# A change to a kernel

A Trainium2 kernel in raw Bass. Each change is traced through the code before it is run; then its result is given, and at the end why.

## The inputs

From the reference program:

~~~python
kernel_name = 'mk_conv_preact_d1_conv_nchw2048_r2_a66e94'
_drawn_inputs = setup_inputs
def setup_inputs(seed: int=0):
    np.random.seed(seed)
    _w = jnp.asarray
    def _rec_inputs():
        import jax
        import jax.numpy as jnp
        _gk = jax.random.key(seed)
        x = -9.26e-05 + 0.9999 * jax.random.normal(jax.random.fold_in(_gk, 1), (4, 1024, 48, 48), jnp.float32)
        return x
    x = _rec_inputs()
    def _L0_conv_setup():
        import jax, jax.numpy as jnp
        import numpy as np
        N, C, H, WD = (4, 1024, 48, 48)
        KH = 9
        key = jax.random.key(seed)
        k1, k2, k3 = jax.random.split(key, 3)
        fea = jax.random.normal(k1, (N, C, H, WD), dtype=jnp.float32)
        W = jax.random.normal(k2, (C, C, KH, 1), dtype=jnp.float32) * 0.01
        b = jax.random.normal(k3, (C,), dtype=jnp.float32) * 0.01
        return {'fea': fea, 'W': W, 'b': b}
    _L0_conv_all = _L0_conv_setup()
    _L0_conv_in = {k: v for k, v in _L0_conv_all.items() if k in ('W', 'b')}
    del _L0_conv_all
    return {'x': x, 'L0_conv_W': _L0_conv_in['W'], 'L0_conv_b': _L0_conv_in['b']}
def setup_inputs(seed=0):
    import zlib
    import numpy as np
    out = dict(_drawn_inputs(seed))
    spreads = {}
    factors = {'L0_conv_b': 8.0}
    for name, (base, spread) in spreads.items():
        noise = np.random.default_rng([zlib.crc32(name.encode()), seed]).standard_normal(out[name].shape)
        drawn = base * np.exp(spread * noise) if base else spread * noise
        out[name] = jnp.asarray(drawn.astype(out[name].dtype))
    for name, factor in factors.items():
        out[name] = (out[name] * factor).astype(out[name].dtype)
    return out
~~~

## The kernel

This version passes the check below. Lines that stand in the diff are not repeated here, as marked.

~~~python
from contextlib import ExitStack
import numpy as np
import concourse.bass as bass
from concourse import mybir
from concourse.alu_op_type import AluOpType as ALU
F32 = mybir.dt.float32
# ... lines 7 to 32 stand in the diff
        def sem(name):
# ... lines 34 to 76 stand in the diff
        spread_ready = sem("spread_ready")
# ... lines 78 to 396 stand in the diff
~~~

## The check

Each version is built for the chip and then run in the instruction-level simulator with its race detector on. The run must end, and the outputs must be finite and agree with the reference within bounds. A version can fail by a data race, a semaphore race, a deadlock, NaN or inf, wrong values, a read of memory that it has not written, or a refusal by the build. The simulator fills memory that was never written with NaN and refuses most reads of bytes that still belong to an earlier tile.

## Change 1, to the kernel above

~~~diff
--- before.py
+++ after.py
@@ -7,26 +7,52 @@
 F32R = mybir.dt.float32r
 ACT = mybir.ActivationFunctionType
 P = 128
-SLOTS = 8
+K = 8
+C = 1024
+H = 48
+NI = 4
+CHUNKS = 3
+Q = 64
+HALF = 512
+PIECE = 256
+PIECES = 4
 GN_GROUP = 32
+NG = C // GN_GROUP
 GN_EPS = 1e-5
-STAT_CHUNKS = 4
-DVE_LO = 3
-WAVE = 5
 BN_DIM = 6
-def build(nc, x_rows, w_t, bias, down_rows, out_rows):
-    H, _, row_elems = x_rows.shape
-    K = w_t.shape[0]
-    C = w_t.shape[2]
-    NI = 4
-    COLS = row_elems // K
-    WIDTH = COLS // NI
-    GROUPS = H // SLOTS
-    STEPS = 2 * (H - 1)
-    TC = K // STAT_CHUNKS
-    LAST = GROUPS - 1
-    assert GROUPS % 2 == 0 and K == SLOTS
-    assert H % SLOTS == 0 and STEPS % 2 == 0 and C == K * P and 2 * COLS <= 512
+TILE_PAIRS = 12
+TILES = 6
+COL_CHUNKS = 4
+LAST_CHUNKS = 8
+A_SLOTS = 6
+A_OWN = 4
+Y_SLOTS = 4
+X_SLOTS = 4
+ROWS = H - 1
+STEPS = CHUNKS * ROWS * 2
+G = STEPS // 2
+V_POOL = 5
+MEMBERS = ((0, 1), (2, 0), (1, 2))
+TAKEN = (0, 2, 1)
+HOMES = ((3, 1), (2, 0), (1, 2))
+SLOTS = 4
+UNITS = ((0, 0), (0, 1), (1, 0), (1, 1), (2, 0), (3, 0), (4, 0), (5, 0), (6, 0), (7, 0),
+         (2, 1), (3, 1), (4, 1), (5, 1), (6, 1), (7, 1))
+TURN_AFTER = {2: (1, 2), 4: (1, 3), 12: (0, 0), 14: (0, 1)}
+def steps_of(g):
+    lower, upper = MEMBERS[g % 3]
+    t = {(2 * g) % 3: 2 * g, (2 * g + 1) % 3: 2 * g + 1}
+    return ((lower, t[lower] // 3), (upper, t[upper] // 3))
+def is_up(step):
+    return step >= ROWS
+def row_of(step):
+    return 2 * ROWS - 1 - step if is_up(step) else step + 1
+def maker(chunk, row):
+    if row == 0:
+        return (0, chunk) if chunk < 2 else (1, 1)
+    g = (3 * (row - 1) + chunk) // 2
+    return g + 2, MEMBERS[g % 3].index(chunk)
+def build(nc, x_seq, w_t, bias, down_seq, out_seq):
     with ExitStack() as ctx:
         def sb(name, shape, dt=F32):
             return ctx.enter_context(nc.sbuf_tensor(name, shape, dt))
@@ -34,43 +60,80 @@
             return ctx.enter_context(nc.semaphore(name))
         w_hi = sb("w_hi", [P, K, C], F32R)
         w_lo = sb("w_lo", [P, K, C], F32R)
-        carry = sb("carry", [P, 2, K, 2, COLS], F32R)
-        xn = sb("xn", [P, 2, K * COLS])
-        x_ring = sb("x_ring", [P, SLOTS, K * COLS])
-        d_ring = sb("d_ring", [P, SLOTS, K * COLS])
-        work = sb("work", [P, K * COLS])
-        summed = sb("summed", [P, 2, COLS])
-        bias_sb = sb("bias_sb", [P, K])
+        st_hi = sb("st_hi", [P, K, SLOTS, Q], F32R)
+        st_lo = sb("st_lo", [P, K, SLOTS, Q], F32R)
+        area = [sb(f"area{a}", [P, TILE_PAIRS * C]) for a in range(2)]
+        a_ring = sb("a_ring", [P, A_OWN * C])
+        bias_sb = sb("bias_sb", [P, C])
+        bn = sb("bn", [P, NG, TILES * BN_DIM])
+        ident = sb("ident", [P, P])
         group_avg = sb("group_avg", [P, P])
-        moments = sb("moments", [P, K * NI, 2])
-        delta = sb("delta", [P, K * NI])
-        spread = sb("spread", [P, K * NI])
-        gn_mean = sb("gn_mean", [P, K * NI])
-        gn_var = sb("gn_var", [P, K * NI])
-        gn_root = sb("gn_root", [P, K * NI])
-        gn_std = sb("gn_std", [P, K * NI])
-        gn_rstd = sb("gn_rstd", [P, K * NI])
+        ones = sb("ones", [P, P])
+        block_a = sb("block_a", [P, Q])
+        block_b = sb("block_b", [P, Q])
+        moments = sb("moments", [P, NG, 2])
+        delta = sb("delta", [P, NG])
+        spread = sb("spread", [P, NG])
+        gn_mean = sb("gn_mean", [P, NG])
+        gn_var = sb("gn_var", [P, NG])
+        gn_root = sb("gn_root", [P, NG])
+        gn_std = sb("gn_std", [P, NG])
+        gn_rstd = sb("gn_rstd", [P, NG])
         eps = sb("eps", [P, 1])
         table_probe = sb("table_probe", [P, 1])
-        bank = [ctx.enter_context(nc.psum_tensor(f"bank{m}", [P, 512], F32)) for m in range(K)]
-        bn = work[:, 0:K * NI * GROUPS * BN_DIM].rearrange("p (c s) -> p c s", c=K * NI)
-        act_part = work[:, :].rearrange("p (m c) -> p m c", m=K)
-        def tile(ring, slot, k):
-            return ring[:, slot, k * COLS:(k + 1) * COLS]
-        w_raw = [d_ring[:, k + 1, 0:C] for k in range(K - 1)] + [xn[:, 0, 0:C]]
-        def by_image(ap):
-            return ap.rearrange("p (n w) -> p n w", w=WIDTH)
-        def spread_over_width(table, k):
-            return table[:, k * NI:(k + 1) * NI].unsqueeze(2).broadcast_to([P, NI, WIDTH])
-        stat_loaded = [[sem(f"stat_loaded{a}_{c}") for c in range(STAT_CHUNKS)] for a in range(2)]
-        last_loaded = [sem(f"last_loaded{k}") for k in range(K)]
+        bank = [ctx.enter_context(nc.psum_tensor(f"bank{b}", [P, HALF], F32)) for b in range(8)]
+        stat_tile = [a[:, :].rearrange("p (j e) -> p j e", j=TILE_PAIRS) for a in area]
+        w_raw = [area[0][:, k * C:(k + 1) * C] for k in range(K)]
+        def late(i):
+            return area[1][:, i * C:(i + 1) * C]
+        y_tile = [late(i) for i in range(Y_SLOTS)]
+        x_tile = [late(Y_SLOTS + i) for i in range(X_SLOTS)]
+        summed = late(Y_SLOTS + X_SLOTS)
+        a_tile = [a_ring[:, i * C:(i + 1) * C] for i in range(A_OWN)]
+        a_tile += [late(Y_SLOTS + X_SLOTS + 1 + i) for i in range(A_SLOTS - A_OWN)]
+        first_x = late(Y_SLOTS + X_SLOTS + 1 + A_SLOTS - A_OWN)
+        def acc(g, half):
+            return bank[2 * (g % 2) + half]
+        def turned(yt, m):
+            return bank[4 + 2 * (yt % 2) + m // 4][:, (m % 4) * P:(m % 4 + 1) * P]
+        def turned_piece(yt, j, lo, hi):
+            b = bank[4 + 2 * (yt % 2) + j // 2]
+            v = b[:, (j % 2) * PIECE:(j % 2 + 1) * PIECE].rearrange("p (m s c) -> p m s c", m=2, s=2)
+            return v[:, :, lo:hi, :]
+        def cols(j):
+            return slice(j * PIECE, (j + 1) * PIECE)
+        def home(st, yt, j):
+            if yt < 2:
+                return st[:, 2 * j:2 * j + 2, (0, 2)[yt]:(2, 3)[yt], :]
+            lower, upper = HOMES[(yt - 2) % 3]
+            if lower < upper:
+                return st[:, 2 * j:2 * j + 2, lower:upper + 1, :]
+            return st[:, 2 * j:2 * j + 2, lower:(upper - 1 if upper else None):upper - lower, :]
+        def halves(yt):
+            return (1, 2) if yt == 1 else (0, 2)
+        def stationary(st, g, k):
+            first = TAKEN[g % 3]
+            return st[:, k, first:first + 2, :].rearrange("p s c -> p (s c)")
+        def per_group(tile):
+            return tile.rearrange("p (i e) -> p i e", e=GN_GROUP)
+        def table(t):
+            return t[:, :].unsqueeze(2).broadcast_to([P, NG, GN_GROUP])
+        stat_loaded = [[sem(f"stat_loaded{a}_{c}") for c in range(COL_CHUNKS)] for a in range(2)]
+        last_loaded = [sem(f"last_loaded{c}") for c in range(LAST_CHUNKS)]
+        first_loaded = [sem(f"first_loaded{i}") for i in range(2)]
         bias_loaded = sem("bias_loaded")
         w_loaded = [sem(f"w_loaded{k}") for k in range(K)]
+        a_loaded = [sem(f"a_loaded{i}") for i in range(A_SLOTS)]
+        x_loaded = [sem(f"x_loaded{i}") for i in range(X_SLOTS)]
+        d_stored = [sem(f"d_stored{i}") for i in range(Y_SLOTS)]
+        out_stored = [sem(f"out_stored{i}") for i in range(X_SLOTS)]
         w_hi_ready = sem("w_hi_ready")
         w_lo_ready = sem("w_lo_ready")
         w_lo_rest_ready = sem("w_lo_rest_ready")
         stats_done = sem("stats_done")
         const_ready = sem("const_ready")
+        mask_step = sem("mask_step")
+        mask_ready = sem("mask_ready")
         bn_step = sem("bn_step")
         moments_ready = sem("moments_ready")
         mean_summed = sem("mean_summed")
@@ -78,319 +141,338 @@
         var_summed = sem("var_summed")
         std_ready = sem("std_ready")
         gn_ready = sem("gn_ready")
-        x_loaded = [sem(f"x_loaded{j}") for j in range(SLOTS)]
-        d_loaded = [sem(f"d_loaded{j}") for j in range(SLOTS)]
-        d_stored = [sem(f"d_stored{j}") for j in range(SLOTS)]
-        out_stored = [sem(f"out_stored{j}") for j in range(SLOTS)]
+        p1_ready = sem("p1_ready")
+        first_centred = sem("first_centred")
         centred = sem("centred")
         xn_ready = sem("xn_ready")
-        psum_ready = sem("psum_ready")
-        act_ready = sem("act_ready")
+        acc_ready = sem("acc_ready")
         sum_ready = sem("sum_ready")
-        row_ready = sem("row_ready")
+        y_ready = sem("y_ready")
+        t_ready = sem("t_ready")
         hi_ready = sem("hi_ready")
-        carry_ready = sem("carry_ready")
+        lo_ready = sem("lo_ready")
         out_ready = sem("out_ready")
+        def y_count(g, j):
+            return PIECES * (g + 1) + j + 1
+        def t_count(yt, j):
+            return PIECES * yt + j + 1
+        downs = [[not is_up(s) for _, s in steps_of(g)] for g in range(G)]
+        stored_rows = {0: (0, 1), 1: (1,)}
+        for g in range(G):
+            stored_rows[g + 2] = tuple(i for i in range(2) if downs[g][i] and row_of(steps_of(g)[i][1]) < H - 1)
+        d_count, so_far = {}, [0] * Y_SLOTS
+        for yt in range(G + 2):
+            so_far[yt % Y_SLOTS] += 16 * len(stored_rows[yt])
+            d_count[yt] = so_far[yt % Y_SLOTS]
+        made_out = {}
+        for g in range(G):
+            made_out[g] = tuple(i for i in range(2) if not downs[g][i] or row_of(steps_of(g)[i][1]) == H - 1)
+        outs = [g for g in range(G) if made_out[g]]
+        norms = [g for g in range(G) if any(downs[g])]
+        assert outs[0] == 69 and all(len(made_out[g]) == 2 for g in outs) and norms == list(range(71))
+        def load_step(g):
+            made = [maker(c, row_of(s))[0] - 2 for c, s in steps_of(g) if is_up(s)]
+            return max([g - A_SLOTS] + [m + 1 for m in made])
+        def seq(chunk, row):
+            return CHUNKS * row + chunk
+        def half(tile, i):
+            return tile[i * Q:(i + 1) * Q, :]
         block = ctx.enter_context(nc.Block())
         @block.sync
         def _(sp):
-            for g in range(LAST):
-                area = g % 2
-                ring = (d_ring, x_ring)[area]
-                h0 = H - SLOTS * (g + 1)
-                for c in range(STAT_CHUNKS):
-                    if g >= 2:
-                        sp.wait_ge(stats_done, (g - 2) * STAT_CHUNKS + c + 1)
-                    cols = slice(c * TC * COLS, (c + 1) * TC * COLS)
-                    sp.dma_start(ring[:, :, cols],
-                                 x_rows[h0:h0 + SLOTS, :, cols].rearrange("h p e -> p h e")
-                                 ).then_inc(stat_loaded[area][c], 16)
-            for k in range(K):
-                if k % TC == 0:
-                    sp.wait_ge(stats_done, (LAST - 2) * STAT_CHUNKS + k // TC + 1)
-                cols = slice(k * COLS, (k + 1) * COLS)
-                sp.dma_start(x_ring[:, :, cols], x_rows[0:SLOTS, :, cols].rearrange("h p e -> p h e")
-                             ).then_inc(last_loaded[k], 16)
-            sp.wait_ge(stats_done, LAST * STAT_CHUNKS)
+            def load_addend(g):
+                for i, (c, s) in enumerate(steps_of(g)):
+                    if is_up(s):
+                        yt = maker(c, row_of(s))[0]
+                        sp.wait_ge(d_stored[yt % Y_SLOTS], d_count[yt])
+                        rows = down_seq[seq(c, row_of(s)), :, :]
+                    else:
+                        rows = x_seq[seq(c, row_of(s)), :, :]
+                    sp.dma_start(half(a_tile[g % A_SLOTS], i), rows).then_inc(a_loaded[g % A_SLOTS], 16)
+            def stat_source(i, lo, hi):
+                j0 = 2 * TILE_PAIRS * i
+                return x_seq[j0:j0 + 2 * TILE_PAIRS, :, lo:hi].rearrange("(j t) q e -> (t q) j e", t=2)
+            for i in range(TILES - 1):
+                for c in range(COL_CHUNKS):
+                    if i >= 2:
+                        sp.wait_ge(stats_done, (i - 2) * COL_CHUNKS + c + 1)
+                    lo, hi = c * C // COL_CHUNKS, (c + 1) * C // COL_CHUNKS
+                    sp.dma_start(stat_tile[i % 2][:, :, lo:hi], stat_source(i, lo, hi)
+                                 ).then_inc(stat_loaded[i % 2][c], 16)
+            for g in range(A_OWN):
+                load_addend(g)
+            for c in range(LAST_CHUNKS):
+                if c % 2 == 0:
+                    sp.wait_ge(stats_done, (TILES - 3) * COL_CHUNKS + c // 2 + 1)
+                lo, hi = c * C // LAST_CHUNKS, (c + 1) * C // LAST_CHUNKS
+                sp.dma_start(stat_tile[1][:, :, lo:hi], stat_source(TILES - 1, lo, hi)).then_inc(last_loaded[c], 16)
+            sp.wait_ge(stats_done, (TILES - 1) * COL_CHUNKS)
             for k in range(K):
                 sp.dma_start(w_raw[k], w_t[k]).then_inc(w_loaded[k], 16)
-            def down_row(g, j):
-                h = SLOTS * g + j
-                sp.wait_ge(xn_ready, K * h)
-                sp.dma_start(x_ring[:, j, :], x_rows[bass.ds(h + SLOTS, 1), :, :].rearrange("o p e -> p (o e)")
-                             ).then_inc(x_loaded[j], 16)
-                sp.wait_ge(row_ready, K * h + K)
-                sp.dma_start(down_rows[bass.ds(h, 1), :, :].rearrange("o p e -> p (o e)"), d_ring[:, j, :]
-                             ).then_inc(d_stored[j], 16)
-            sp.wait_ge(row_ready, K)
-            with sp.Fori(0, GROUPS - 1) as g:
-                for j in range(SLOTS):
-                    down_row(g, j)
-            def up_row(back, j, load_x, load_d):
-                done = SLOTS * back + SLOTS - j
-                h = (back * -SLOTS) + (H - SLOTS + j)
-                sp.wait_ge(out_ready, K * done)
-                sp.dma_start(out_rows[bass.ds(h, 1), :, :].rearrange("o p e -> p (o e)"), x_ring[:, j, :]
-                             ).then_inc(out_stored[j], 16)
-                if load_d:
-                    sp.wait_ge(d_stored[j], 16 * (GROUPS - 1))
-                    sp.dma_start(d_ring[:, j, :],
-                                 down_rows[bass.ds(h - SLOTS, 1), :, :].rearrange("o p e -> p (o e)")
-                                 ).then_inc(d_loaded[j], 16)
-                if load_x:
-                    above = (j + 1) % SLOTS
-                    stored = back + 1 if j < SLOTS - 1 else back
-                    sp.wait_ge(out_stored[above], 16 * stored)
-                    sp.dma_start(x_ring[:, above, :],
-                                 x_rows[bass.ds(h + 1 - SLOTS, 1), :, :].rearrange("o p e -> p (o e)")
-                                 ).then_inc(x_loaded[above], 16)
-            for j in reversed(range(SLOTS)):
-                up_row(0, j, j < SLOTS - 1, True)
-            with sp.Fori(1, GROUPS - 1) as back:
-                for j in reversed(range(SLOTS)):
-                    up_row(back, j, True, True)
-            for j in reversed(range(1, SLOTS)):
-                up_row(GROUPS - 1, j, j == SLOTS - 1, False)
-            for k in range(K):
-                sp.wait_ge(out_ready, K * (H - 1) + k + 1)
-                sp.dma_start(out_rows[0, :, k * COLS:(k + 1) * COLS], tile(x_ring, 0, k)).then_inc(out_stored[0], 16)
-            sp.wait_ge(out_stored[0], 16 * (GROUPS - 1 + K))
-            for j in range(1, SLOTS):
-                sp.wait_ge(out_stored[j], 16 * GROUPS)
+            sp.wait_ge(stats_done, (TILES - 1) * COL_CHUNKS + LAST_CHUNKS)
+            for i, (yt, c) in enumerate(((0, 0), (0, 1), (1, 0), (1, 2))):
+                dst = y_tile[0] if yt == 0 else first_x
+                sp.dma_start(half(dst, i % 2), x_seq[c, :, :]).then_inc(first_loaded[yt], 16)
+            for g in range(A_OWN, A_SLOTS):
+                load_addend(g)
+            sp.wait_ge(y_ready, PIECES)
+            for i, c in enumerate((0, 1)):
+                sp.dma_start(down_seq[c, :, :], half(y_tile[0], i)).then_inc(d_stored[0], 16)
+            sp.wait_ge(p1_ready, 1)
+            sp.dma_start(down_seq[2, :, :], half(y_tile[1], 1)).then_inc(d_stored[1], 16)
+            def store_out(g):
+                sp.wait_ge(out_ready, outs.index(g) + 1)
+                for i, (c, s) in enumerate(steps_of(g)):
+                    sp.dma_start(out_seq[seq(c, row_of(s)), :, :], half(x_tile[g % X_SLOTS], i)
+                                 ).then_inc(out_stored[g % X_SLOTS], 16)
+            for g in range(G):
+                sp.wait_ge(y_ready, y_count(g, PIECES - 1))
+                for i in stored_rows[g + 2]:
+                    c, s = steps_of(g)[i]
+                    yt = g + 2
+                    sp.dma_start(down_seq[seq(c, row_of(s)), :, :], half(y_tile[yt % Y_SLOTS], i)
+                                 ).then_inc(d_stored[yt % Y_SLOTS], 16)
+                for to in range(g, min(G, g + A_SLOTS + 1)):
+                    if to >= A_SLOTS and load_step(to) == g:
+                        load_addend(to)
+                if g - 1 in outs:
+                    store_out(g - 1)
+                to = g + 2
+                if to in outs:
+                    before = outs.index(to) // X_SLOTS
+                    if before:
+                        sp.wait_ge(out_stored[to % X_SLOTS], 32 * before)
+                    for i, (c, s) in enumerate(steps_of(to)):
+                        sp.dma_start(half(x_tile[to % X_SLOTS], i), x_seq[seq(c, row_of(s)), :, :]
+                                     ).then_inc(x_loaded[to % X_SLOTS], 16)
+            store_out(G - 1)
+            for i in range(X_SLOTS):
+                sp.wait_ge(out_stored[i], 32 * len([g for g in outs if g % X_SLOTS == i]))
         @block.gpsimd
         def _(pool):
-            for k in range(K - DVE_LO):
+            pool.memset(ones[:, :], 1.0).then_inc(mask_step, 1)
+            pool.memset(block_a[:, :], 1.0 / GN_GROUP).then_inc(mask_step, 1)
+            pool.memset(block_b[:, :], 1.0 / GN_GROUP).then_inc(mask_step, 1)
+            pool.wait_ge(mask_step, 3)
+            pool.affine_select(out=ident[:, :], in_=ones[:, :], pattern=[[-1, P]], compare_op=ALU.is_equal,
+                               fill=0.0, base=0, channel_multiplier=1).then_inc(mask_ready, 1)
+            def of_images(tile, pattern, base, mult):
+                v = tile[:, :].rearrange("p (n w) -> p n w", n=NI)
+                return pool.affine_select(out=v, in_=v, pattern=pattern, compare_op=ALU.is_ge, fill=0.0,
+                                          base=base, channel_multiplier=mult)
+            w = Q // NI
+            of_images(block_a, [[-w, NI], [0, w]], 0, 1).then_inc(mask_step, 1)
+            of_images(block_b, [[-w, NI], [0, w]], -Q, 1).then_inc(mask_step, 1)
+            pool.wait_ge(mask_step, 5)
+            of_images(block_a, [[w, NI], [0, w]], w - 1, -1).then_inc(mask_step, 1)
+            of_images(block_b, [[w, NI], [0, w]], Q + w - 1, -1).then_inc(mask_step, 1)
+            pool.wait_ge(mask_step, 7)
+            for i in range(2):
+                pool.tensor_tensor(group_avg[:, i * Q:(i + 1) * Q], block_a[:, :], block_b[:, :],
+                                   ALU.add).then_inc(mask_ready, 1)
+            for k in range(V_POOL):
                 pool.wait_ge(w_hi_ready, k + 1)
                 pool.tensor_tensor(w_lo[:, k, :], w_raw[k], w_hi[:, k, :].bitcast(F32),
                                    ALU.subtract).then_inc(w_lo_ready, 1)
             pool.wait_ge(gn_ready, 1)
-            def normalise(g, j, reloaded, reused):
-                h = SLOTS * g + j
-                if reloaded:
-                    pool.wait_ge(x_loaded[j], 16 * g)
-                for k in range(K):
-                    if reused:
-                        pool.wait_ge(row_ready, K * (h - 2) + k + 1)
-                    dst = by_image(tile(xn, j % 2, k))
-                    pool.tensor_tensor(dst, by_image(tile(x_ring, j, k)), spread_over_width(gn_mean, k),
-                                       ALU.subtract).then_inc(centred, 1)
-                    pool.wait_ge(centred, K * (h - 1) + k + 1)
-                    pool.tensor_tensor(dst, dst, spread_over_width(gn_rstd, k), ALU.mult).then_inc(xn_ready, 1)
-            for j in range(1, SLOTS):
-                if j == 2:
-                    pool.wait_ge(w_lo_rest_ready, DVE_LO)
-                normalise(0, j, False, j > 2)
-            with pool.Fori(1, GROUPS) as g:
-                for j in range(SLOTS):
-                    normalise(g, j, True, True)
-            def output(back, j, loaded, made=carry_ready):
-                done = SLOTS * back + SLOTS - j
-                if loaded:
-                    pool.wait_ge(x_loaded[j], 16 * (GROUPS - 1 + back))
-                for k in range(K):
-                    pool.wait_ge(made, K * (H - 2 + done) + k + 1)
-                    pool.tensor_tensor(tile(x_ring, j, k), tile(x_ring, j, k), tile(d_ring, j, k),
-                                       ALU.add).then_inc(out_ready, 1)
-            for j in reversed(range(SLOTS)):
-                output(0, j, False)
-            with pool.Fori(1, GROUPS - 1) as back:
-                for j in reversed(range(SLOTS)):
-                    output(back, j, True)
-            for j in reversed(range(1, SLOTS)):
-                output(GROUPS - 1, j, True)
-            output(GROUPS - 1, 0, True, row_ready)
+            def normalise(g):
+                pool.wait_ge(a_loaded[g % A_SLOTS], 32 * (g // A_SLOTS + 1))
+                parts = Q * sum(downs[g])
+                assert downs[g][0]
+                t = per_group(a_tile[g % A_SLOTS])[0:parts]
+                pool.tensor_tensor(t, t, table(gn_mean)[0:parts], ALU.subtract).then_inc(centred, 1)
+                pool.wait_ge(centred, g + 1)
+                pool.tensor_tensor(t, t, table(gn_rstd)[0:parts], ALU.mult).then_inc(xn_ready, 1)
+            def first_tile():
+                pool.wait_ge(first_loaded[1], 32)
+                pool.tensor_tensor(per_group(y_tile[1]), per_group(first_x), table(gn_mean),
+                                   ALU.subtract).then_inc(first_centred, 1)
+                pool.wait_ge(first_centred, PIECES + 1)
+                pool.tensor_tensor(per_group(y_tile[1]), per_group(y_tile[1]), table(gn_rstd),
+                                   ALU.mult).then_inc(p1_ready, 1)
+            def output(g):
+                n = outs.index(g)
+                pool.wait_ge(x_loaded[g % X_SLOTS], 32 * (n // X_SLOTS + 1))
+                pool.wait_ge(y_ready, y_count(g, PIECES - 1))
+                t = x_tile[g % X_SLOTS]
+                pool.tensor_tensor(t, t, y_tile[(g + 2) % Y_SLOTS], ALU.add).then_inc(out_ready, 1)
+            first_tile()
+            for g in norms:
+                normalise(g)
+            for g in outs:
+                output(g)
         @block.scalar
         def _(act):
-            act.dma_start(bias_sb[:, :], bias).then_inc(bias_loaded, 16)
+            act.dma_start(bias_sb[:, :], bias[0:1, :].broadcast_to([P, C])).then_inc(bias_loaded, 16)
             act.wait_ge(const_ready, 1)
             act.activation(table_probe[:, :], eps[:, 0:1], ACT.Sqrt)
             for k in range(2):
                 act.wait_ge(w_loaded[k], 16)
                 act.activation(w_hi[:, k, :], w_raw[k], ACT.Copy).then_inc(w_hi_ready, 1)
             act.wait_ge(var_summed, 1)
-            act.activation(gn_std[:, :], bank[1][:, 0:K * NI], ACT.Sqrt, bias=eps[:, 0:1]).then_inc(std_ready, 1)
+            act.activation(gn_std[:, :], bank[7][:, 0:NG], ACT.Sqrt, bias=eps[:, 0:1]).then_inc(std_ready, 1)
             for k in range(2, K):
                 act.wait_ge(w_loaded[k], 16)
                 act.activation(w_hi[:, k, :], w_raw[k], ACT.Copy).then_inc(w_hi_ready, 1)
-            act.wait_ge(bias_loaded, 16)
-            with act.Fori(0, STEPS) as s:
-                for m in range(K):
-                    act.wait_ge(psum_ready, K * s + m + 1)
-                    act.activation(act_part[:, m, :], bank[m][:, COLS:2 * COLS], ACT.Identity,
-                                   bias=bias_sb[:, m:m + 1]).then_inc(act_ready, 1)
+            def split_hi(yt, j):
+                act.wait_ge(t_ready, t_count(yt, j))
+                act.activation(home(st_hi, yt, j), turned_piece(yt, j, *halves(yt)), ACT.Copy).then_inc(hi_ready, 1)
+            for yt in range(G + 1):
+                for j in range(PIECES):
+                    split_hi(yt, j)
         @block.vector
         def _(dve):
-            dve.memset(group_avg[:, :], 0.0).then_inc(bn_step, 1)
+            dve.memset(eps[:, :], GN_EPS).then_inc(const_ready, 1)
+            def group_stats(i, lo, hi):
+                for n in range(lo, hi):
+                    final = dve.bn_stats(bn[:, n, i * BN_DIM:(i + 1) * BN_DIM],
+                                         stat_tile[i % 2][:, :, n * GN_GROUP:(n + 1) * GN_GROUP])
+                return final
+            for i in range(TILES - 1):
+                for c in range(COL_CHUNKS):
+                    dve.wait_ge(stat_loaded[i % 2][c], 16 * (i // 2 + 1))
+                    group_stats(i, c * NG // COL_CHUNKS, (c + 1) * NG // COL_CHUNKS).then_inc(stats_done, 1)
+            def group_moments(c):
+                dve.wait_ge(stats_done, (TILES - 1) * COL_CHUNKS + c + 1)
+                for n in range(c * NG // LAST_CHUNKS, (c + 1) * NG // LAST_CHUNKS):
+                    final = dve.bn_aggr(moments[:, n, :], bn[:, n, :])
+                final.then_inc(moments_ready, 1)
+            for c in range(LAST_CHUNKS):
+                dve.wait_ge(last_loaded[c], 16)
+                group_stats(TILES - 1, c * NG // LAST_CHUNKS, (c + 1) * NG // LAST_CHUNKS).then_inc(stats_done, 1)
+                if c >= 1:
+                    group_moments(c - 1)
+            group_moments(LAST_CHUNKS - 1)
+            dve.wait_ge(mean_summed, 1)
+            dve.wait_ge(moments_ready, LAST_CHUNKS)
+            dve.tensor_tensor(delta[:, :], moments[:, :, 0], bank[6][:, 0:NG], ALU.subtract).then_inc(bn_step, 1)
             dve.wait_ge(bn_step, 1)
-            for q in range(0, P, GN_GROUP):
-                dve.memset(group_avg[q:q + GN_GROUP, q:q + GN_GROUP], 1.0 / GN_GROUP)
-            dve.memset(eps[:, :], GN_EPS).then_inc(const_ready, 1)
-            def channel_stats(ring, g, tiles):
-                for i in range(tiles.start * NI, tiles.stop * NI):
-                    last = dve.bn_stats(bn[:, i, g * BN_DIM:(g + 1) * BN_DIM], ring[:, :, i * WIDTH:(i + 1) * WIDTH])
-                return last
-            for g in range(LAST):
-                for c in range(STAT_CHUNKS):
-                    dve.wait_ge(stat_loaded[g % 2][c], 16 * (g // 2 + 1))
-                    channel_stats((d_ring, x_ring)[g % 2], g, range(c * TC, (c + 1) * TC)).then_inc(stats_done, 1)
-            def channel_moments(k):
-                dve.wait_ge(stats_done, LAST * STAT_CHUNKS + k + 1)
-                for i in range(k * NI, (k + 1) * NI):
-                    last = dve.bn_aggr(moments[:, i, :], bn[:, i, :])
-                last.then_inc(moments_ready, 1)
-            for k in range(K):
-                dve.wait_ge(last_loaded[k], 16)
-                channel_stats(x_ring, LAST, range(k, k + 1)).then_inc(stats_done, 1)
-                if k >= 1:
-                    channel_moments(k - 1)
-            channel_moments(K - 1)
-            dve.wait_ge(mean_summed, 1)
-            dve.wait_ge(moments_ready, K)
-            dve.tensor_tensor(delta[:, :], moments[:, :, 0], bank[0][:, 0:K * NI], ALU.subtract).then_inc(bn_step, 1)
+            dve.tensor_tensor(spread[:, :], delta[:, :], delta[:, :], ALU.mult).then_inc(bn_step, 1)
             dve.wait_ge(bn_step, 2)
-            dve.tensor_tensor(spread[:, :], delta[:, :], delta[:, :], ALU.mult).then_inc(bn_step, 1)
-            dve.wait_ge(bn_step, 3)
             dve.tensor_tensor(spread[:, :], spread[:, :], moments[:, :, 1], ALU.add).then_inc(spread_ready, 1)
-            dve.tensor_copy(gn_mean[:, :], bank[0][:, 0:K * NI]).then_inc(bn_step, 1)
+            dve.tensor_copy(gn_mean[:, :], bank[6][:, 0:NG]).then_inc(bn_step, 1)
             dve.wait_ge(var_summed, 1)
             dve.wait_ge(std_ready, 1)
             dve.reciprocal(gn_root[:, :], gn_std[:, :]).then_inc(bn_step, 1)
-            dve.tensor_scalar(gn_var[:, :], bank[1][:, 0:K * NI], GN_EPS, None, ALU.add).then_inc(bn_step, 1)
-            dve.wait_ge(bn_step, 5)
+            dve.tensor_scalar(gn_var[:, :], bank[7][:, 0:NG], GN_EPS, None, ALU.add).then_inc(bn_step, 1)
+            dve.wait_ge(bn_step, 4)
             dve.tensor_tensor(spread[:, :], gn_root[:, :], gn_root[:, :], ALU.mult).then_inc(bn_step, 1)
-            dve.wait_ge(bn_step, 7)
+            dve.wait_ge(bn_step, 6)
             dve.scalar_tensor_tensor(out=delta[:, :], in0=spread[:, :], scalar=-0.5, in1=gn_var[:, :],
                                      op0=ALU.mult, op1=ALU.mult).then_inc(bn_step, 1)
-            dve.wait_ge(bn_step, 8)
+            dve.wait_ge(bn_step, 7)
             dve.scalar_tensor_tensor(out=gn_rstd[:, :], in0=delta[:, :], scalar=1.5, in1=gn_root[:, :],
                                      op0=ALU.add, op1=ALU.mult).then_inc(gn_ready, 1)
-            def split(row, parity, j, m):
-                dve.wait_ge(row_ready, K * row + m + 1)
-                dve.tensor_copy(carry[:, parity, m, 0, :], tile(d_ring, j, m)).then_inc(hi_ready, 1)
-                dve.wait_ge(hi_ready, K * row + m + 1)
-                dve.tensor_tensor(carry[:, parity, m, 1, :], tile(d_ring, j, m),
-                                  carry[:, parity, m, 0, :].bitcast(F32), ALU.subtract).then_inc(carry_ready, 1)
+            def split_lo(yt, j):
+                dve.wait_ge(hi_ready, t_count(yt, j))
+                dve.tensor_tensor(home(st_lo, yt, j), turned_piece(yt, j, *halves(yt)),
+                                  home(st_hi, yt, j).bitcast(F32), ALU.subtract).then_inc(lo_ready, 1)
             dve.wait_ge(gn_ready, 1)
-            for m in range(K):
-                for i in range(m * NI, (m + 1) * NI):
-                    cols = slice(i * WIDTH, (i + 1) * WIDTH)
-                    last = dve.tensor_scalar(d_ring[:, 0, cols], x_ring[:, 0, cols], gn_mean[:, i:i + 1],
-                                             gn_rstd[:, i:i + 1], ALU.subtract, ALU.mult)
-                last.then_inc(row_ready, 1)
-                split(0, 0, 0, m)
-            for k in range(K - DVE_LO, K):
+            dve.wait_ge(first_loaded[0], 32)
+            per = PIECE // GN_GROUP
+            for j in range(PIECES):
+                t = per_group(y_tile[0])[:, j * per:(j + 1) * per]
+                dve.tensor_tensor(t, t, table(gn_mean)[:, j * per:(j + 1) * per], ALU.subtract
+                                  ).then_inc(first_centred, 1)
+                dve.wait_ge(first_centred, j + 1)
+                dve.tensor_tensor(t, t, table(gn_rstd)[:, j * per:(j + 1) * per], ALU.mult).then_inc(y_ready, 1)
+            for j in range(PIECES):
+                split_lo(0, j)
+            for k in range(V_POOL, K):
                 dve.wait_ge(w_hi_ready, k + 1)
                 dve.tensor_tensor(w_lo[:, k, :], w_raw[k], w_hi[:, k, :].bitcast(F32),
                                   ALU.subtract).then_inc(w_lo_rest_ready, 1)
-            def tile_of(ring, slot):
-                return lambda m: tile(ring, slot, m)
-            def row_tiles(row, j, parity, addend, xn_before=None, last=False):
-                for m in range(K):
-                    n = K * (row - 1) + m
-                    dve.wait_ge(act_ready, n + 1)
-                    dve.tensor_tensor(summed[:, m % 2, :], bank[m][:, 0:COLS], act_part[:, m, :],
-                                      ALU.add).then_inc(sum_ready, 1)
-                    dve.wait_ge(sum_ready, n + 1)
-                    if xn_before is not None:
-                        dve.wait_ge(xn_ready, xn_before + m + 1)
-                    dve.scalar_tensor_tensor(out=tile(d_ring, j, m), in0=summed[:, m % 2, :], scalar=0.0,
-                                             in1=addend(m), op0=ALU.max, op1=ALU.add).then_inc(row_ready, 1)
-                    if not last:
-                        split(row, parity, j, m)
-            def down_row(g, j, reused):
-                h = SLOTS * g + j
-                if reused:
-                    dve.wait_ge(d_stored[j], 16 * g)
-                row_tiles(h, j, j % 2, tile_of(xn, j % 2), K * (h - 1))
-            for j in range(1, SLOTS):
-                down_row(0, j, False)
-            with dve.Fori(1, GROUPS) as g:
-                for j in range(SLOTS):
-                    down_row(g, j, True)
-            def up_row(back, j, loaded, last=False):
-                row = H - 1 + SLOTS * back + SLOTS - 1 - j
-                if loaded:
-                    dve.wait_ge(d_loaded[j], 16 * back)
-                row_tiles(row, j, j % 2, tile_of(d_ring, j), last=last)
-            for j in reversed(range(SLOTS - 1)):
-                up_row(0, j, False)
-            with dve.Fori(1, GROUPS - 1) as back:
-                for j in reversed(range(SLOTS)):
-                    up_row(back, j, True)
-            for j in reversed(range(1, SLOTS)):
-                up_row(GROUPS - 1, j, True)
-            up_row(GROUPS - 1, 0, True, last=True)
+            for j in range(PIECES):
+                split_lo(1, j)
+            dve.wait_ge(bias_loaded, 16)
+            def add_row(g, j):
+                yt = g + 2
+                dve.tensor_tensor(summed[:, cols(j)], acc(g, j // 2)[:, (j % 2) * PIECE:(j % 2 + 1) * PIECE],
+                                  bias_sb[:, cols(j)], ALU.add).then_inc(sum_ready, 1)
+                if j == 0:
+                    if any(downs[g]):
+                        dve.wait_ge(xn_ready, g + 1)
+                    if not all(downs[g]):
+                        dve.wait_ge(a_loaded[g % A_SLOTS], 32 * (g // A_SLOTS + 1))
+                    if yt >= Y_SLOTS:
+                        dve.wait_ge(d_stored[yt % Y_SLOTS], d_count[yt - Y_SLOTS])
+                    if g - Y_SLOTS in outs:
+                        dve.wait_ge(out_ready, outs.index(g - Y_SLOTS) + 1)
+                dve.wait_ge(sum_ready, PIECES * g + j + 1)
+                dve.scalar_tensor_tensor(out=y_tile[yt % Y_SLOTS][:, cols(j)], in0=summed[:, cols(j)], scalar=0.0,
+                                         in1=a_tile[g % A_SLOTS][:, cols(j)], op0=ALU.max, op1=ALU.add
+                                         ).then_inc(y_ready, 1)
+            for g in range(G):
+                for o in range(2):
+                    dve.wait_ge(acc_ready, 2 * g + o + 1)
+                    for j in (2 * o, 2 * o + 1):
+                        add_row(g, j)
+                    if g < G - 1:
+                        for j in (2 * o, 2 * o + 1):
+                            split_lo(g + 2, j)
         @block.tensor
         def _(pe):
-            pe.wait_ge(const_ready, 1)
-            pe.wait_ge(moments_ready, K)
-            pe.matmul(bank[0][:, 0:K * NI], group_avg[:, :], moments[:, :, 0],
-                      start=True, stop=True).then_inc(mean_summed, 1)
+            pe.wait_ge(mask_ready, 3)
+            pe.wait_ge(moments_ready, LAST_CHUNKS)
+            pe.matmul(bank[6][:, 0:NG], group_avg[:, :], moments[:, :, 0], start=True, stop=True
+                      ).then_inc(mean_summed, 1)
             pe.wait_ge(spread_ready, 1)
-            pe.matmul(bank[1][:, 0:K * NI], group_avg[:, :], spread[:, :],
-                      start=True, stop=True).then_inc(var_summed, 1)
-            def product(parity, m, k):
-                out_cols = slice(m * P, (m + 1) * P)
-                pe.matmul(bank[m][:, 0:2 * COLS], w_hi[:, k, out_cols],
-                          carry[:, parity, k, :, :].rearrange("p s c -> p (s c)"), start=(k == 0), stop=False)
-                last = pe.matmul(bank[m][:, 0:COLS], w_lo[:, k, out_cols], carry[:, parity, k, 0, :],
-                                 start=False, stop=(k == K - 1))
-                if k == K - 1:
-                    last.then_inc(psum_ready, 1)
-            for k in range(K - DVE_LO):
-                pe.wait_ge(w_lo_ready, k + 1)
-                pe.wait_ge(carry_ready, k + 1)
-                for m in range(K):
-                    product(0, m, k)
-            pe.wait_ge(w_lo_rest_ready, DVE_LO)
-            pe.wait_ge(carry_ready, K)
-            for m in range(K):
-                for k in range(K - DVE_LO, K):
-                    product(0, m, k)
-            for t in range(WAVE):
-                pe.wait_ge(carry_ready, K + t + 1)
-                for m in range(t):
-                    product(1, m, t)
-                for k in range(t + 1):
-                    product(1, t, k)
-            pe.wait_ge(carry_ready, 2 * K)
-            for m in range(WAVE):
-                for k in range(WAVE, K):
-                    product(1, m, k)
-            for m in range(WAVE, K):
-                for k in range(K):
-                    product(1, m, k)
-            with pe.Fori(1, STEPS // 2) as pair:
-                for parity in range(2):
-                    done = K * (2 * pair + parity)
-                    pe.wait_ge(carry_ready, done + K - 2)
-                    for k in range(K - 2):
-                        product(parity, 0, k)
-                    pe.wait_ge(carry_ready, done + K - 1)
-                    product(parity, 0, K - 2)
-                    for k in range(K - 1):
-                        product(parity, 1, k)
-                    pe.wait_ge(carry_ready, done + K)
-                    product(parity, 0, K - 1)
-                    product(parity, 1, K - 1)
-                    for m in range(2, K):
-                        for k in range(K):
-                            product(parity, m, k)
+            pe.matmul(bank[7][:, 0:NG], group_avg[:, :], spread[:, :], start=True, stop=True
+                      ).then_inc(var_summed, 1)
+            def turn(yt, j):
+                for m in (2 * j, 2 * j + 1):
+                    final = pe.transpose(turned(yt, m), y_tile[yt % Y_SLOTS][:, m * P:(m + 1) * P], ident[:, :])
+                final.then_inc(t_ready, 1)
+            def unit(g, k, o):
+                final = k == K - 1
+                if (k, o) in ((k, 0),):
+                    pe.wait_ge(hi_ready, t_count(g + 1 if g else 0, k // 2))
+                if g == 0 and o == 0:
+                    pe.wait_ge(w_hi_ready, k + 1)
+                out, span = acc(g, o)[:, :], slice(o * HALF, (o + 1) * HALF)
+                pe.matmul(out, stationary(st_hi, g, k), w_hi[:, k, span], start=(k == 0), stop=False)
+                if g == 0 and o == 0:
+                    if k < V_POOL:
+                        pe.wait_ge(w_lo_ready, k + 1)
+                    else:
+                        pe.wait_ge(w_lo_rest_ready, k - V_POOL + 1)
+                pe.matmul(out, stationary(st_hi, g, k), w_lo[:, k, span], start=False, stop=False)
+                if o == 0:
+                    pe.wait_ge(lo_ready, t_count(g + 1 if g else 0, k // 2))
+                last = pe.matmul(out, stationary(st_lo, g, k), w_hi[:, k, span], start=False, stop=final)
+                if final:
+                    last.then_inc(acc_ready, 1)
+            for j in range(PIECES):
+                pe.wait_ge(y_ready, j + 1)
+                turn(0, j)
+            for g in range(G):
+                for n, (k, o) in enumerate(UNITS):
+                    unit(g, k, o)
+                    if g == 0 and n in (6, 8):
+                        pe.wait_ge(p1_ready, 1)
+                        for j in ((0, 1), (2, 3))[n == 8]:
+                            turn(1, j)
+                    if n in TURN_AFTER:
+                        before, j = TURN_AFTER[n]
+                        of = g - before
+                        if 0 <= of < G - 1:
+                            pe.wait_ge(y_ready, y_count(of, j))
+                            turn(of + 2, j)
 def kernel(x, L0_conv_W, L0_conv_b):
     import concourse.bacc as bacc
     from concourse.bass_utils import run_bass_kernel_spmd
     x, w, b = np.asarray(x), np.asarray(L0_conv_W), np.asarray(L0_conv_b)
-    N, C, H, W = x.shape
-    K = C // P
+    N, C_, H_, W = x.shape
     tap = (w.shape[2] - 1) // 2
-    x_rows = np.ascontiguousarray(x.reshape(N, K, P, H, W).transpose(3, 2, 1, 0, 4)).reshape(H, P, K * N * W)
-    w_t = np.ascontiguousarray(w[:, :, tap, 0].T).reshape(K, P, C)
-    bias = np.ascontiguousarray(b.reshape(K, P).T)
+    w16 = W // CHUNKS
+    x_seq = np.ascontiguousarray(x.reshape(N, C_, H_, CHUNKS, w16).transpose(2, 3, 0, 4, 1)).reshape(H_ * CHUNKS, Q, C_)
+    w_t = np.ascontiguousarray(w[:, :, tap, 0].T).reshape(K, P, C_)
+    bias = np.ascontiguousarray(b.reshape(1, C_))
     nc = bacc.Bacc("TRN2", target_bir_lowering=False, num_devices=1)
-    arrays = {"x_rows": x_rows, "w_t": w_t, "bias": bias}
+    arrays = {"x_seq": x_seq, "w_t": w_t, "bias": bias}
     ins = [nc.dram_tensor(name, a.shape, F32, kind="ExternalInput").ap() for name, a in arrays.items()]
-    down_rows = nc.dram_tensor("down_rows", x_rows.shape, F32, kind="Internal").ap()
-    out_rows = nc.dram_tensor("out_rows", x_rows.shape, F32, kind="ExternalOutput").ap()
-    build(nc, *ins, down_rows, out_rows)
-    got = run_bass_kernel_spmd(nc, [arrays], core_ids=[0]).results[0]["out_rows"]
-    return np.ascontiguousarray(got.reshape(H, P, K, N, W).transpose(3, 2, 1, 0, 4)).reshape(N, C, H, W)
+    down_seq = nc.dram_tensor("down_seq", x_seq.shape, F32, kind="Internal").ap()
+    out_seq = nc.dram_tensor("out_seq", x_seq.shape, F32, kind="ExternalOutput").ap()
+    build(nc, *ins, down_seq, out_seq)
+    got = run_bass_kernel_spmd(nc, [arrays], core_ids=[0]).results[0]["out_seq"]
+    return np.ascontiguousarray(got.reshape(H_, CHUNKS, N, w16, C_).transpose(2, 4, 0, 1, 3)).reshape(N, C_, H_, W)
~~~

### Trace

1. Diff, in order.
   - Constants: rows become 64-row chunk steps, with `STEPS`=282 and G=141. `MEMBERS`, `TAKEN`, `HOMES`, `UNITS`, `TURN_AFTER` are new.
   - Memory: `st_hi`/`st_lo`, two 12-tile `area` buffers, `a_ring`, `bias_sb`, masks, eight banks. `w_raw` aliases `area[0]`; `y_tile`, `x_tile`, `summed`, two `a_tile` slots and `first_x` alias `area[1]`.
   - Semaphores: new `first_loaded`, `mask_step`, `mask_ready`, `p1_ready`, `first_centred`, `acc_ready`, `y_ready`, `t_ready`, `lo_ready`, with the `a_loaded` and store counters.
   - Sync queue: statistics loads, weights, first tiles, addends, stores.
   - Pool: masks, `w_lo`, `first_tile`, `normalise`, `output`.
   - Scalar: `w_hi`, `split_hi`. Vector: statistics, first tile, `split_lo`, `add_row`. Tensor: sums, transposes, three products per unit.
   - Host layout follows the chunks.

2. Space, per partition in bytes. `w_hi` and `w_lo` take 65536, `st_*` 16384, `area` 98304, `a_ring` 16384, `bias_sb` 4096, `bn` 4608, `ident`/`group_avg`/`ones` 1536, the blocks 512, `moments` 256, seven tables 896, the two scalars 8. The total is 208520. The Trainium skill's SBUF page gives about 208 KiB usable, so about 4 KB remain. The aliases in `area[1]` run 4+4+1+2, and `first_x` is index 11 of 12. Space holds.

3. Does an alias overwrite live statistics? Weights wait `stats_done` at 20, when tile 4 in `area[0]` is finished. The first tiles wait `(TILES - 1) * COL_CHUNKS + LAST_CHUNKS` = 28, so tile 5 in `area[1]` is finished. Early addends use only the four slots of `a_ring`. Last tile, c=0, waits 13, the first chunk of tile 3. No overlap survives these waits.

4. Are the stationary slots right? For g%3=0, chunks (0,1) sit in slots 0,1, and the outputs go to `HOMES` (3,1). Group 1 reads slots 2,3 for chunks 2,0; group 2 reads slots 1,2 for chunks 1,2. Group 1 writes (2,0), group 2 writes (1,2), and group 3 reads 0,1 again. The starting tiles fill 0,1 and, through `halves(1)`, slot 2 with chunk 2. `3:0:-2` names 3,1 and `2:None:-2` names 2,0. No printed line shows the builder refusing a negative step, and the verdict does not rest on it.

5. Can a split overwrite a slot that PE still reads? `turn(g+2, 0)` follows n=12, after units (0,1) and (1,1); its split writes k=0,1. `turn(g+2, 1)` follows n=14, after (2,1) and (3,1). Pieces 2 and 3 turn in the next group at n=2 and n=4, before unit (4,0) needs them. The skill's TensorE page says matmuls complete in program order, so `t_ready` covers the earlier reads.

6. Do the engines wait in a circle around group 0? PE needs `y_ready` for `turn(0, j)`; DVE makes it after `gn_ready`. PE at n=6 needs `p1_ready`; Pool reaches `first_tile` after five `w_lo` products, which need only ACT's copies. ACT makes all eight `w_hi` before its splits. DVE then runs `split_lo(0, j)`, three `w_lo`, and `split_lo(1, j)`, which needs PE past n=8; that needs `w_lo_rest_ready` 1..3, already given. In a middle group, `add_row(g, 0..1)` needs only the n=9 finish. No cycle appears.

7. First-tile normalisation on DVE. It waits `gn_ready` and `first_loaded[0]`, then for each j:
   `dve.tensor_tensor(t, t, ..., ALU.subtract).then_inc(first_centred, 1)`
   `dve.wait_ge(first_centred, j + 1)`
   `dve.tensor_tensor(t, t, ..., ALU.mult).then_inc(y_ready, 1)`.
   The wait must show that piece j's subtract has landed. The skill's VectorE page says that the drain alone does not make a same-engine read-after-write safe, so the wait is the needed protection.

8. Who else increments `first_centred`? Pool in `first_tile`:
   `pool.tensor_tensor(per_group(y_tile[1]), per_group(first_x), ...).then_inc(first_centred, 1)`, then `pool.wait_ge(first_centred, PIECES + 1)`.
   Pool's wait is for 5, the sum of DVE's four increments and its own, so it cannot pass early. DVE's waits for 1, 2, 3, 4 lie below that sum.

9. Does an order keep Pool's increment after DVE's four? Pool's subtract waits `w_hi_ready` up to 5, `gn_ready` 1 and `first_loaded[1]` 32. DVE waits `gn_ready` 1 and `first_loaded[0]` 32. Both start from the same `gn_ready`; nothing in Pool's path waits on `y_ready` or any DVE piece. The four first-tile DMAs are issued one after another, but `first_loaded` does not order the two subtracts either.

10. Run it. If Pool's increment lands first, `first_centred` is 1 before DVE's j=0 subtract completes. `wait_ge(first_centred, 1)` passes on Pool's increment, and the multiply may read `y_tile[0]` columns not yet centred. If Pool's lands after j=0, the same holds for the wait at 2. In every schedule the four waits can be met by differing sets of increments from two unordered engines. This is a defect in the semaphore protocol even where timing happens to give right data.

11. Remaining counters. `mask_step` and `mask_ready` are Pool's alone; `bn_step` is DVE's; `w_lo_ready` and `w_lo_rest_ready` are separate for the two engines. `y_ready` and `lo_ready` have one incrementer, and `centred` is separate from `first_centred`. A full slot of `a_loaded` is 32 from two DMAs, and the waits ask for whole multiples.

12. PSUM. Pieces 0 and 1 of one transposed tile share a bank, since `turned_piece` uses `j // 2`. `split_hi(yt, 1)` on ACT may read while `split_lo(yt, 0)` on DVE reads, and `turn(yt, 1)` may write while ACT reads piece 0. Bytes are disjoint, but the skill's PSUM page warns that the guard is bank by quadrant. It is a second possible finding, and it first arises after `y_ready`, thus after the waits of step 7.

13. Weighing. Space, aliases, slot rotation and wait order hold on the printed lines. The shared `first_centred` comes first in time, and the missing order holds on every schedule. The bank sharing of step 12 is later. The forecast is a semaphore race at DVE's `first_centred` waits, with a data race as the nearest alternative.

Verdict before the run: it fails with a semaphore race (chance of passing: 7 in 100).

### Result

The version failed with a semaphore race.

~~~text
SemaphoreRace: Pool (I-1276) increments semaphore 160:first_centred from 3 to 4 and is not ordered after DVE (I-3223)'s wait for it >= 1, which can be met by DVE (I-3221) (incremented it to 1) and also by this update: on hardware the wait may pass after either.
~~~

## Trying a fix

Steps 8 to 10 found it: Pool's I-1276, which took `first_centred` from 3 to 4, is the `first_tile` subtract, unordered after the vector engine's wait for 1, meant for its own I-3221. Pool's subtract needs a separate semaphore, with its wait lowered to 1.

~~~diff
--- before.py
+++ after.py
@@ -144,4 +144,5 @@
         p1_ready = sem("p1_ready")
         first_centred = sem("first_centred")
+        p1_centred = sem("p1_centred")
         centred = sem("centred")
         xn_ready = sem("xn_ready")
@@ -287,6 +288,6 @@
                 pool.wait_ge(first_loaded[1], 32)
                 pool.tensor_tensor(per_group(y_tile[1]), per_group(first_x), table(gn_mean),
-                                   ALU.subtract).then_inc(first_centred, 1)
-                pool.wait_ge(first_centred, PIECES + 1)
+                                   ALU.subtract).then_inc(p1_centred, 1)
+                pool.wait_ge(p1_centred, 1)
                 pool.tensor_tensor(per_group(y_tile[1]), per_group(y_tile[1]), table(gn_rstd),
                                    ALU.mult).then_inc(p1_ready, 1)
~~~

After the patch `first_centred` has only the vector engine's four increments and `p1_centred` only Pool's one, so each wait can be met only by the subtract it protects. Pool's old wait also covered the vector subtracts, but those touch `y_tile[0]` and Pool touches `y_tile[1]`, so nothing is lost. One more semaphore is used and no memory. The remaining risk is a later fault, above all the shared transpose banks of step 12. Chance of passing: 82 in 100.

The patched version failed with a data race.

~~~text
PsumBankConflict: PSUM bank conflict (core 0): PE WRITE(bank4) and the earlier Activation READ(bank4) both use PSUM bank 4, partitions 0-31, and nothing orders them: the earlier instruction is Activation instruction #12 and engine PE is only synchronized with Activation instructions through #5. Two engines may not access one 2048-byte PSUM bank within the same 32-partition quadrant at the same time, reads included and whether or not their bytes overlap (here partitions 0-127 on Activation and 0-127 on PE): the bank is one single-ported RAM per partition and the hardware does not arbitrate. On trn2 the NEFF runs to completion and NRT reports TRAINIUM_NC_ERROR_TYPE_PSUM_COLLISION (NRT_EXEC_COMPLETED_WITH_ERR, code 1004), a colliding read can return corrupted data and a colliding Activation or DVE write is mostly dropped; measured for every pairing of a PE write, an Activation read or write and a DVE read or write in one block, clean across quadrants and across banks. Order the two with a semaphore wait, or put them on different banks. (neuron-cc's scheduler fences such pairs, in a pass
~~~

### A second try, on top of the first

The `first_centred` race is gone; the PSUM fault that step 12 suspected now shows. The message pairs a PE write with Activation instruction #12, both on bank 4. Counted from 1 with the bias DMA, #12 is `split_hi(0, 0)`, so the write is likely `turn(0, 1)`, which waits only for `y_ready`. `m // 4` and `j // 2` put two pieces in one bank, so the next piece's transpose can meet the previous piece's readers; `split_hi(yt, 1)` can also meet `split_lo(yt, 0)`. A repair needs one bank per piece: `bank[4 + j]`, reused by every tile. Waits would stall the early turns, whereas reuse is already ordered: from group 1 on, each turn follows the PE's `lo_ready` wait for that piece's previous tile.

~~~diff
--- before.py
+++ after.py
@@ -96,8 +96,8 @@
             return bank[2 * (g % 2) + half]
         def turned(yt, m):
-            return bank[4 + 2 * (yt % 2) + m // 4][:, (m % 4) * P:(m % 4 + 1) * P]
+            return bank[4 + m // 2][:, (m % 2) * P:(m % 2 + 1) * P]
         def turned_piece(yt, j, lo, hi):
-            b = bank[4 + 2 * (yt % 2) + j // 2]
-            v = b[:, (j % 2) * PIECE:(j % 2 + 1) * PIECE].rearrange("p (m s c) -> p m s c", m=2, s=2)
+            b = bank[4 + j]
+            v = b[:, 0:PIECE].rearrange("p (m s c) -> p m s c", m=2, s=2)
             return v[:, :, lo:hi, :]
         def cols(j):
~~~

Pieces never share a bank, and within one piece transpose, high split and low split follow each other through `t_ready` and `hi_ready`. The risk is the lost double buffer. In group 0, `turn(1, j)` follows the waits for tile 0's low splits, and `turn(2, 0)` waits for `y_ready`, which the vector engine raises after all of tile 1's. Banks 6 and 7 are free of statistics by then. No wait is added, so no cycle appears; a further hidden fault remains possible. Chance of passing: 85 in 100.

The patched version passed the check.

The run confirms both patches together: neither fault shows and no later one appears. It was not run on a chip. The bank layout was not tested without the new semaphore. Together they cure both faults and add no wait. The second gives up the double buffer of transposed tiles: the same piece of consecutive tiles now uses one bank. The second try's "A repair needs one bank per piece" is too strict: as the message says, ordering the two accesses with a semaphore wait is a repair too.

## Why change 1 failed

An increment that a wait did not count is safe when it is ordered after the wait, or after the increments that the wait counted; here it was ordered after neither. This follows from how a wait for at least a count works. Before the change Pool alone incremented `centred`, and the vector engine centred and scaled each piece of the first row in one `tensor_scalar`.

The second fault has its own rule, from the Trainium skill's PSUM page: two engines may use one bank in the same 32-partition quadrant only when ordered, even on disjoint bytes. Before the change each `bank[m]` passed from PE to ACT by `psum_ready`, to DVE by `act_ready`, and back to PE through `carry_ready`.

A chip could be harmed by the first fault too. A wait met by Pool's increment releases the multiply while its subtract is in flight, and the skill's VectorE page measures stale reads for a same-engine read-after-write without a semaphore.

The trace in hindsight. The forecast was right, by the real cause: steps 8 and 9 decided it.

Step 6, "needs only the n=9 finish", is false: `add_row` at j=0 also waits on `xn_ready` or `a_loaded`, on `d_stored` once `yt >= Y_SLOTS`, and in places on `out_ready`. Step 6's "needs `w_lo_rest_ready` 1..3" is also off by one: the turns at n=8 follow unit (6,0), which waits only for 2, and unit (7,0) at n=9 is the one that waits for 3. All three are given before `split_lo(1, j)`, so no circle follows from it.

Step 12, "thus after the waits of step 7", is false: `turn(0, 1)` needs only `y_ready` 2, so DVE's waits for 3 and 4 may still be ahead when PE writes bank 4 beside ACT's read of piece 0. Step 13's "is later" rests on the same claim, though the run did report the semaphore race first.

The first message did not show step 12's bank sharing, but the run of the first try did: it was a real second fault, not only a possible finding.

To carry over. When a change lets two engines increment one semaphore, check every wait on it: a wait below the total of all increments can be met by the wrong engine; it is safe when each increment that the wait does not count is ordered after the wait, or after the increments that it counts. Then check each PSUM bank by itself: disjoint columns do not separate two engines within one 32-partition quadrant.
